# A change to a kernel

A Trainium2 kernel in raw Bass. Each change is traced through the code before it is run; then its result is given, and at the end why.

## The inputs

The reference program's inputs, by name, type and shape:

~~~text
L0_attn_x: float32 [4, 1024, 128]
L0_attn_w_q: float32 [128, 128]
L0_attn_w_k: float32 [128, 128]
L0_attn_w_v: float32 [128, 128]
L0_ffn_wg: float32 [128, 8]
L0_ffn_W: float32 [8, 128, 128]
L0_ffn_b: float32 [8, 128]
L1_attn_Wu: float32 [128, 128]
L1_attn_bu: float32 [128]
L1_attn_Wv: float32 [128, 128]
L1_attn_bv: float32 [128]
L1_attn_W1: float32 [64, 64]
L1_attn_b1: float32 [64]
L1_attn_W2: float32 [64, 64]
L1_attn_b2: float32 [64]
L1_attn_W3: float32 [64, 128]
L1_attn_b3: float32 [128]
L1_attn_Wo: float32 [128, 128]
L1_attn_bo: float32 [128]
L1_ffn_Wg: float32 [128, 8]
L1_ffn_W1: float32 [8, 128, 256]
L1_ffn_b1: float32 [8, 256]
L1_ffn_W2: float32 [8, 256, 128]
L1_ffn_b2: float32 [8, 128]
~~~

## The kernel

This version passes the check below. Parts that the changes do not touch are left out, as marked.

~~~python
from contextlib import ExitStack
import numpy as np
import concourse.bass as bass
from concourse import mybir
F32 = mybir.dt.float32
BF16 = mybir.dt.bfloat16
I32 = mybir.dt.int32
ALU = mybir.AluOpType
ACT = mybir.ActivationFunctionType
X = mybir.AxisListType.X
P = 128
D = 128
B, L = 4, 1024
T = B * L
NT = T // P
# ... lines 16 to 139 left out
PAIRS1 = TILES1 // 2
# ... lines 141 to 172 left out
        vu = [("vu", k) for k in range(len(VU_ORDER))]
        return (vu[:5] + [("t", 2 * B - 2), ("t", 2 * B - 1)] + vu[5:8] + [("g", B - 1)] + vu[8:12] + [("rc", 2)] + vu[12:]
                + [("fw", c) for c in range(NC)])
    if FORWARD_AT[1] <= r < FORWARD_AT[1] + NC // 2:
        return [("fw", NC + 2 * (r - FORWARD_AT[1]) + u) for u in range(2)]
    for h in range(HALF):
        at = INVERSE_AT[h]
        if at <= r < at + NC // 2:
            return [("inv", NC * h + 2 * (r - at) + u) for u in range(2)]
        k = r - BACK_AT[h]
        if 0 <= k <= 4:
            return ([("yt", 4 * h + k)] if k < 4 else []) + ([("wo", 4 * h + k - 1)] if k else [])
    return []
def two_layer_kernel(nc, x_in, cst_in, rope_in, fw_in, iv_in, pe_in, wqk_in, wvg_in, w0_in, b0_in,
                     fsmall_in, wv_in, wu_in, wg1_in, bvuo_in, wo_in,
                      w12_in, out):
    ctx = ExitStack()
    with ctx:
        def sb(name, shape, dt=F32):
            return ctx.enter_context(nc.sbuf_tensor(name, shape, dt))
        def ps(name, shape):
            return ctx.enter_context(nc.psum_tensor(name, shape, F32))
        def sem(name):
            return ctx.enter_context(nc.semaphore(name))
        slots0 = nc.dram_tensor("slots0", (SLOTS0, ROWW), F32, kind="Internal").ap()
        slots1 = nc.dram_tensor("slots1", (SLOTS1, ROWW), F32, kind="Internal").ap()
        moe0 = nc.dram_tensor("moe0", (T, D), F32, kind="Internal").ap()
        moe1 = nc.dram_tensor("moe1", (2 * T, D), F32, kind="Internal").ap()
        xres = sb("xres", [P, NT, D])
        row = sb("row", [P, NT, ROWW])
        xT = sb("xT", [P, T])
        cst = sb("cst", [P, NCONST])
        identb = sb("identb", [P, P], BF16)
        beforeb = sb("beforeb", [P, P], BF16)
        maskb = sb("maskb", [P, P], BF16)
        onesb = sb("onesb", [P, P], BF16)
        w0 = sb("w0", [P, E, D])
        bias = sb("bias", [P, NBIAS])
        biasb = sb("biasb", [P, NBIAS], BF16)
        pickb = sb("pickb", [P, P], BF16)
        w12 = sb("w12", [P, E, W_COLS])
        ring = sb("ring", [P, W_RING * W_COLS])
        wv = sb("wv", [P, D])
        wu = sb("wu", [P, D])
        wg1 = sb("wg1", [P, E])
        wo = sb("wo", [P, D])
        mats = sb("mats", [P, NC, 4, P])
        hspec = sb("hspec", [P, NC, 2, D])
        hspec0 = sb("hspec0", [P, 2, 2, D])
        pair_w = [ring[:, 2 * n * W_COLS:2 * (n + 1) * W_COLS].rearrange("p (n h) -> p n h", h=W_COLS) for n in range(RING_PAIRS)]
        stats = sb("stats", [P, NT, 6])
        mv = sb("mv", [P, NT, 2])
        rstd = sb("rstd", [P, NT])
        veps = sb("veps", [P, NT])
        nbias = veps
        xs = sb("xs", [P, UNROLL, ROWW])
# ... lines 229 to 238 stand in the diff
        m2 = sb("m2", [P, NT])
        best = sb("best", [P, NT])
        gate0 = sb("gate0", [P, NT])
        gate1 = sb("gate1", [P, NT])
        gate2 = sb("gate2", [P, NT])
        em2 = sb("em2", [P, NT])
        slot0 = sb("slot0", [P, NT], I32)
        slot1 = sb("slot1", [P, NT], I32)
        slot2 = sb("slot2", [P, NT], I32)
        cnt_i = sb("cnt_i", [P, E], I32)
        cnt_t = sb("cnt_t", [P, E], I32)
        ntile = sb("ntile", [P, E])
        ctile = sb("ctile", [P, E])
        base = sb("base", [P, E])
        ones8 = sb("ones8", [P, E])
        ecnt = sb("ecnt", [1, TILES1H])
        expert = sb("expert", [1, TILES1], I32)
        WORK = 17408
        work = sb("work", [P, WORK])
        place = [0]
        def part(n, shape=None, **kw):
            a = work[:, place[0]:place[0] + n]
            place[0] += n
            assert place[0] <= WORK
            return a.rearrange(shape, **kw) if shape else a
        rope = part(2 * L, "p (a m) -> p a m", a=2)
        wqk = part(4 * D, "p (a e) -> p a e", a=4)
        wvg = part(VGW)
        vsb = part(NT * D, "p (i d) -> p i d", d=D)
        negmax = part(NT)
        rsum = part(NT)
        rrec = part(NT)
        y0 = part(J * D, "p (j d) -> p j d", d=D)
        qk = [part(2 * L, "p (a m) -> p a m", a=2) for _ in range(2)]
        rtmp = part(2 * 512, "p (a m) -> p a m", a=2)
        prob = [part(L) for _ in range(2)]
        pT = [part(L, "p (j q) -> p j q", q=P) for _ in range(2)]
        hx, ht, hg, pe_sb = (w12[:, :, :].rearrange("p e h -> p (e h)")[:, n * L:(n + 1) * L] for n in range(4))
        y0_groups = [y0, *(ring[:, n * J * D:(n + 1) * J * D].rearrange("p (j d) -> p j d", d=D) for n in range(2)), y0]
        fw_small = ring[:, 0:2 * FO + D + 2]
        filt_v, filt_spec = ys, hspec
        filt_pm = hx.rearrange("p (a j w) -> p a j w", a=2, w=D)
        filt_ej = ht[:, 0:4 * D].rearrange("p (s x w) -> p s x w", s=2, w=D)
        filt_uv = hg[:, 0:4 * D].rearrange("p (s a w) -> p s a w", s=2, w=D)
        f1w, f2w = fw_small[0:FO, 0:FO], fw_small[0:FO, FO:2 * FO]
        f3w = fw_small[0:FO + 1, 2 * FO:2 * FO + D]
        f1b, f2b = fw_small[0:FO, 2 * FO + D:2 * FO + D + 1], fw_small[0:FO, 2 * FO + D + 1:2 * FO + D + 2]
        place[0] = 0
        uu = part(NT * D, "p (i d) -> p i d", d=D)
        vv = [part(J * W, "p (j w) -> p j w", w=W) for _ in range(HALF)]
        spec0 = part(NC * 2 * W)
        spec = [a.rearrange("p (c a w) -> p c a w", a=2, w=W) for a in (spec0, xT[:, :])]
        yT = spec0
        moe_back = [xT[:, n * 1024:(n + 1) * 1024].rearrange("p (i k d) -> p i k d", k=2, d=D) for n in range(NT // 8)]
        moe_back_a = [row[:, HT * b:HT * (b + 1), :].rearrange("p i w -> p (i w)")[:, 0:2 * J * D]
                      .rearrange("p (i k d) -> p i k d", k=2, d=D) for b in range(2)]
# ... lines 295 to 303 left out
        S = [ps(f"psS{n}", [P, 2, 512]) for n in range(2)]
        TP = [ps(f"psT{n}", [P, 512]) for n in range(2)]
        O = [ps(f"psO{n}", [P, 512]) for n in range(2)]
        SB = [S[0][:, 0, :], S[0][:, 1, :], S[1][:, 0, :], S[1][:, 1, :]]
# ... lines 308 to 385 left out
        o_done = sem("o_done")
# ... lines 387 to 390 left out
        e_y = [sem(f"e_y{l}") for l in range(2)]
# ... lines 392 to 394 left out
        e_ha = sem("e_ha")
# ... lines 396 to 410 left out
        b_full = sem("b_full")
        b_free = sem("b_free")
        conv_done = sem("conv_done")
        yt_full = sem("yt_full")
        yt_free = sem("yt_free")
        wo_full = sem("wo_full")
        wo_done = sem("wo_done")
        back_a_loaded = [sem(f"back_a_loaded{b}") for b in range(2)]
        back_loaded = [sem(f"back_loaded{n}") for n in range(NT // 8)]
        gated2 = sem("gated2")
        sums_a = sem("sums_a")
        out_a = sem("out_a")
        out_ready = sem("out_ready")
        stored = sem("stored")
        issued = sem("issued")
        T_USES, O_USES = [], []
        for n in range(NT):
            T_USES += [("p", n, c) for c in range((n % J + 4) // 4)]
            if n == FILT_RADIX_AT - 1:
                T_USES += [("h", 0), ("h", 1)]
            if n in (FILT_DFT_AT, FILT_DFT_AT + 1):
                T_USES += [("f", 2 * (n - FILT_DFT_AT) + u) for u in range(2)]
            if n:
                O_USES.append(("o", n - 1))
            T_USES += [("x", e) for e in expert0_at(n)]
            O_USES += [("y", e) for e in expert0_at(n - 1)]
            if gates_at(n):
                g = GATES_AT.index(n)
                T_USES += [("t", 2 * g), ("t", 2 * g + 1)]
                O_USES.append(("g", g))
            if n == COUNTS_AT:
                O_USES.append(("c", 1))
        O_USES.append(("o", NT - 1))
        T_AT = {use: u for u, use in enumerate(T_USES)}
        O_AT = {use: u for u, use in enumerate(O_USES)}
        SECOND = [n for n in range(NT) if n % J >= 4]
        def t_bank(*use):
            return TP[T_AT[use] % 2]
        def o_bank(*use):
            return O[O_AT[use] % 2]
        def pt_full_at(n, c):
            return sum(use[0] == "p" for use in T_USES[:T_AT[("p", n, c)] + 1])
        def wait_emptied(eng, uses, u):
            if u < 2:
                return
            kind, n, *c = uses[u - 2]
            if kind == "p":
                eng.wait_ge(*((pt_dve, SECOND.index(n) + 1) if c[0] else (pt_act, n + 1)))
            elif kind == "c":
                eng.wait_ge(rt, routing_step(n - 1, R1_CUM))
            else:
                if kind == "t":
                    n += 2 * B
                if kind == "h":
                    n = 4 * n + 3
                eng.wait_ge({"h": filt_v_done, "x": e_xT[0], "f": fs_free, "t": tr_free, "g": lg1_done, "o": o_done, "y": e_ys[0]}[kind], n + 1)
        C_USES = [use for r in range(PRELUDE, PAIRS1) for use in conv_at(r)]
        C_AT = {use: u for u, use in enumerate(C_USES)}
        def c_bank(*use):
            return SB[C_AT[use] % 4]
        def wait_c_emptied(eng, *use):
            if C_AT[use] < 4:
                return
            kind, n = C_USES[C_AT[use] - 4]
            if kind == "rc":
                eng.wait_ge(rt, routing_step(n - 1, R1_CUM))
            else:
                done = {"vu": uv_taken, "t": tr_free, "g": lg1_done, "fw": x_free, "inv": b_free, "yt": yt_free, "wo": wo_done}
                eng.wait_ge(done[kind], n + 1 + (2 * B if kind == "t" else 0))
        S_USES = [("pr", 0), ("pr", 1), ("s", 0)]
        for n in range(NT):
            for b, h in projections_at(n):
                S_USES += [("pr", 4 * b + 2 * h + u) for u in range(2)]
            if n + 1 < NT:
                S_USES.append(("s", n + 1))
            if n in FILT_AT:
                S_USES.append(("f", FILT_AT.index(n)))
        LAST_S, seen = {}, {}
        for use in S_USES:
# ... lines 490 to 495 stand in the diff
            tt, stt = eng.tensor_tensor, eng.scalar_tensor_tensor
            def did(ins):
                ins.then_inc(steps, 1)
                count[0] += 1
                return count[0]
            def after(step):
                eng.wait_ge(steps, step)
            p_, m_ = pm_[:, 0], pm_[:, 1]
            if count[0]:
                after(count[0])
            s1 = did(tt(p_, v[:, 0:4], v[:, 4:8], ALU.add))
            yield
            s2 = did(tt(m_, v[:, 0:4], v[:, 4:8], ALU.subtract))
            yield
            after(s1)
            did(tt(a[:, 1], p_[:, 0:2], p_[:, 2:4], ALU.subtract))
            yield
            s4 = did(tt(uv_[:, 0], p_[:, 0:2], p_[:, 2:4], ALU.add))
            yield
            after(s2)
            did(tt(uv_[:, 1, 0], m_[:, 1], m_[:, 3], ALU.subtract))
            yield
            s8 = did(tt(uv_[:, 1, 1], m_[:, 1], m_[:, 3], ALU.add))
            yield
            after(s4)
            did(tt(a[:, 0, 0], uv_[:, 0, 0], uv_[:, 0, 1], ALU.add))
            yield
            did(tt(a[:, 0, 1], uv_[:, 0, 0], uv_[:, 0, 1], ALU.subtract))
            yield
            s11 = did(stt(ej_[:, 0], m_[:, 2:4], RC, v[:, 0:2], ALU.mult, ALU.add))
            yield
            s12 = did(stt(ej_[:, 1], p_[:, 2:4], RC, v[:, 4:6], ALU.mult, ALU.add))
            yield
            after(s8)
            did(stt(a[:, 2], uv_[:, 1], RC, m_[:, 0:3:2], ALU.mult, ALU.add))
            yield
            s10 = did(stt(a[:, 3], uv_[:, 1], -RC, m_[:, 0:3:2], ALU.mult, ALU.add))
            yield
            after(s12)
            did(stt(v[:, 0:2], m_[:, 2:4], -RC, v[:, 0:2], ALU.mult, ALU.add))
            yield
            s14 = did(stt(v[:, 4:6], p_[:, 2:4], -RC, v[:, 4:6], ALU.mult, ALU.add))
            yield
            after(s10)
            did(stt(uv_[:, 0, 0], ej_[:, 1, 1], -TAU, ej_[:, 0, 1], ALU.mult, ALU.add))
            yield
            s16 = did(stt(uv_[:, 0, 1], ej_[:, 0, 1], TAU, ej_[:, 1, 1], ALU.mult, ALU.add))
            yield
            after(s14)
            did(stt(uv_[:, 1, 0], v[:, 1], -TAU, v[:, 5], ALU.mult, ALU.subtract))
            yield
            s18 = did(stt(uv_[:, 1, 1], v[:, 5], -TAU, v[:, 1], ALU.mult, ALU.add))
            yield
            after(s16)
            did(stt(a[:, 4], uv_[:, 0], TC, ej_[:, :, 0], ALU.mult, ALU.add))
# ... lines 551 to 648 left out
        def _(pool):
# ... lines 650 to 683 left out
            def send_back(l, n, dst, bound):
# ... lines 685 to 687 left out
                pool.indirect_dma_start(
                    dst[:, :], bass.IndirectOffsetOnAxis(ap=row_slots[l][m][:, D:ROWW].bitcast(I32), axis=0),
                    ys[:, n % UNROLL, :], None, bounds_check=bound, oob_is_err=False,
# ... lines 691 to 736 left out
            for p in range(PAIRS1):
# ... lines 738 to 744 left out
        def _(act):
# ... lines 746 to 750 left out
            def take_transposes(k0):
                for u in range(2):
                    act.wait_ge(tr_full, k0 + u + 1)
                    act.activation(xT[:, 512 * ((k0 + u) % 8):512 * ((k0 + u) % 8) + 512], TP[u][:, :],
                                   ACT.Copy).then_inc(tr_free, 1)
            def take_values(g):
                take_transposes(2 * g)
                for u in range(4):
# ... lines 759 to 761 left out
                    pv = O[n % 2][:, 0:2 * VGW].rearrange("p (i w) -> p i w", w=VGW)
# ... lines 763 to 842 left out
                                   w12[:, bass.ds(e, 1), :].rearrange("p e h -> p (e h)"), ACT.Copy).then_inc(e_w, 1)
            exp_rows(0)
            for n in range(NT):
                take_pt(n)
                if n + 1 < NT:
                    exp_rows(n + 1)
                if n in FILT_AT:
                    act.wait_ge(filt_loaded, 32)
                    filter_layer(FILT_AT.index(n))
                if n - 1 in FILT_AT:
                    filter_tanh(FILT_AT.index(n - 1))
                if n == FILT_RADIX_AT - 1:
                    filter_values()
                if n in (FILT_DFT_AT, FILT_DFT_AT + 1):
                    for u in range(2):
                        filter_spectrum(2 * (n - FILT_DFT_AT) + u)
                if n == FILT_DFT_AT + 2:
                    filter_class0()
                if 0 <= n - SPLIT_AT < 2 * len(PARTS) and (n - SPLIT_AT) % 2 == 0:
                    split_bias((n - SPLIT_AT) // 2)
                for g, part in NORM_AT.get(n, []):
                    norm_rows(g, part)
                if gates_at(n):
                    g = GATES_AT.index(n)
                    for u in (2 * g, 2 * g + 1):
                        take_transposed(u, t_bank("t", u))
                    take_gates(g, o_bank("g", g))
                if n == COUNTS_AT - 1:
                    routing_exp(0)
                if n == COUNTS_AT:
                    second_exp(0)
                for e in expert0_at(n):
                    act.wait_ge(e_t[0], e + 1)
                    if e >= 2:
                        act.wait_ge(e_y[0], e - 1)
                    act.activation(xsT0[e % 2], t_bank("x", e)[:, :], ACT.Copy).then_inc(e_xT[0], 1)
            def take_projection(u):
                act.wait_ge(uvg_full, u + 1)
                if u == 8:
                    act.wait_ge(y0_used, NT)
                unit = VU_ORDER[u]
                q = unit % 8
                b, j = divmod(4 * q, J)
                o = vv[b // 2][:, j:j + 4, (b % 2) * D:(b % 2 + 1) * D] if unit < 8 else uu[:, 4 * q:4 * q + 4, :]
                act.activation(o, c_bank("vu", u).rearrange("p (t d) -> p t d", d=D), ACT.Copy).then_inc(uv_taken, 1)
            def take_inverse(v):
                act.wait_ge(b_full, v + 1)
                act.activation(spec[v // NC][:, v % NC, :, :].rearrange("p a w -> p (a w)"),
                               c_bank("inv", v), ACT.Copy).then_inc(b_free, 1)
            def take_y(q):
                act.wait_ge(yt_full, q + 1)
                act.activation(yT[:, 512 * q:512 * q + 512], c_bank("yt", q), ACT.Copy).then_inc(yt_free, 1)
            def take_rows(p):
                act.wait_ge(e_t[1], p + 1)
                if p >= 2:
                    act.wait_ge(e_h, p - 1)
# ... lines 899 to 913 stand in the diff
                        take_projection(k)
                    if kind == "t":
                        take_transposed(k, c_bank("t", k))
                    if kind == "g":
                        take_gates(k, c_bank("g", k))
                        routing_exp(1)
                    if kind == "rc":
                        second_exp(1)
                    if kind == "inv":
# ... lines 923 to 932 stand in the diff
                    i = HT + 4 * m + t
                    last = act.activation(moe_back[m][:, t, 1, :], moe_back[m][:, t, 1, :], ACT.Copy,
                                          scale=gate2[:, i:i + 1])
                last.then_inc(gated2, 1)
        @block.tensor
        def _(pe):
            def mm(o, lhsT, rhs, start=True, stop=True):
                return pe.matmul(o, lhsT, rhs, start=start, stop=stop)
            def transpose_tokens(k):
                for u in range(2):
                    n = 2 * k + u
                    if n >= 2:
                        pe.wait_ge(tr_free, n - 1)
                    for q in range(4):
                        i = 4 * (n % 8) + q
                        pe.wait_ge(xn_done, NT * (k // B) + i + 1)
                        last = pe.transpose(TP[u][:, q * P:(q + 1) * P], row[:, i, 0:D], ident)
                    last.then_inc(tr_full, 1)
            def values_and_gates(g):
                for u in range(4):
                    n = 4 * g + u
                    pe.wait_ge(tr_free, 2 * g + u // 2 + 1)
                    if n >= 2:
                        pe.wait_ge(vg_free, n - 1)
                    for q in range(2):
                        i = 2 * n + q
                        last = mm(O[n % 2][:, q * VGW:(q + 1) * VGW], xT[:, i * P:(i + 1) * P], wvg)
                    last.then_inc(vg_full, 1)
            def routing_counts(k, bank):
                half = k - 1 if k else None
                pe.wait_ge(rt, routing_step(half, R1_OH) if k else R0_OH)
                n = E * (HT if k else NT)
                mm(bank[:, 0:n], beforeb[:, :], one_hots(half))
                mm(bank[:, n:2 * n], onesb[:, :], one_hots(half)).then_inc(rt_mm, 1)
            def filter_layer(k):
                if k:
                    pe.wait_ge(f_dve, 2 * k)
                if k < 2:
                    wait_scores_bank(("f", k))
                    for h in range(2):
                        r = (pe_sb[0:FO, :], hg[0:FO, :])[k][:, 512 * h:512 * h + 512]
                        last = mm(S[0][0:FO, h, :], (f1w, f2w)[k], r)
                else:
                    pe.wait_ge(twos_done, 1)
                    for j in range(J):
                        if j % 4 == 0:
                            wait_emptied(pe, T_USES, T_AT[("h", j // 4)])
                        last = mm(t_bank("h", j // 4)[:, (j % 4) * P:(j % 4) * P + P], hg[0:FO + 1, j * P:(j + 1) * P], f3w)
                last.then_inc(f_full, 1)
            def dft(o, a, c, s):
                for n in range(2):
                    mm(o[n], mats[:, c, 2 * n, :], a[:, 0, :], stop=False)
                    last = mm(o[n], mats[:, c, 2 * n + 1, :], a[:, 1, :], start=False)
                last.then_inc(s, 1) if s else None
            def filter_spectrum(u):
                pe.wait_ge(fw_loaded, 16)
# ... lines 989 to 993 left out
            def project(b, h):
                for u in (2 * h, 2 * h + 1):
# ... lines 996 to 998 left out
                    for a in range(2):
                        last = mm(slot[:, a, :], wqk[:, 2 * (u % 2) + a, :],
                                  xT[:, b * L + 512 * (u // 2):b * L + 512 * (u // 2) + 512])
                    last.then_inc(pr_full, 1)
            def scores(n):
# ... lines 1004 to 1007 left out
                for c in range((i + 4) // 4):
                    w = min(512, (i + 1) * P - 512 * c)
                    diagonal = c == i // 4
                    last = mm(S[n % 2][:, c, 0:w], q, qk[b % 2][:, 1, 512 * c:512 * c + w], stop=not diagonal)
                    if diagonal:
                        last = mm(S[n % 2][:, c, w - P:w], identb[:, :], maskb[:, :], start=False)
                last.then_inc(s_full, 1)
            def wait_scores_bank(use):
                before = LAST_S[use]
                if before is not None:
                    kind, n = before
                    pe.wait_ge(*{"pr": (rope_mul, 2 * n + 2), "s": (exp_done, n + 1), "f": (f_act, 3 * n + 1)}[kind])
# ... lines 1020 to 1028 left out
            def weigh_values(n):
# ... lines 1030 to 1032 left out
                for j in range(i + 1):
                    if j == 4:
                        pe.wait_ge(pt_dve, SECOND.index(n) + 1)
                    last = mm(o_bank("o", n)[:, 0:D], pT[n % 2][:, j, :], vsb[:, b * J + j, :], start=j == 0, stop=j == i)
# ... lines 1037 to 1042 left out
            def gates(g, bank):
                pe.wait_ge(l1_w_loaded, 16 * N_L1W)
                for i in range(J * g, J * g + J):
                    pe.wait_ge(tr_free, 2 * B + i // 4 + 1)
                    last = mm(bank[:, (i % J) * E:(i % J) * E + E], xT[:, i * P:(i + 1) * P], wg1[:, :])
# ... lines 1048 to 1055 left out
            def expert0_out(e):
# ... lines 1057 to 1059 left out
                for t in range(GROUP):
                    last = mm(o_bank("y", e)[:, t * D:(t + 1) * D], xsT0[e % 2][:, t * P:(t + 1) * P], w0[:, e, :])
                last.then_inc(e_y[0], 1)
# ... lines 1063 to 1074 left out
            routing_counts(0, O[0])
# ... lines 1076 to 1106 left out
                    routing_counts(1, o_bank("c", 1))
            weigh_values(NT - 1)
            def bias_of_four_tiles(o, at):
                mm(o.rearrange("p (t d) -> p t d", d=D), pickb[0:96, :],
                   biasb[0:96, at:at + D].unsqueeze(1).to_broadcast([96, 4, D]), stop=False)
            def project_vu(u):
                wait_c_emptied(pe, "vu", u)
                unit = VU_ORDER[u]
                o = c_bank("vu", u)
                bias_of_four_tiles(o, (BV_AT, BU_AT)[unit // 8])
                for t in range(4):
                    i = 4 * (unit % 8) + t
                    last = mm(o[:, t * D:(t + 1) * D], xT[:, i * P:(i + 1) * P], (wv, wu)[unit // 8][:, :], start=False, stop=t == 3)
                last.then_inc(uvg_full, 1)
            pe.wait_ge(exp_done, NT)
            pe.wait_ge(split_done, len(PARTS))
            pe.wait_ge(pick_done, 4)
            def forward(u):
                if u % NC == 0:
                    pe.wait_ge(rad, RAD_F * (u // NC + 1))
                pe.wait_ge(*((mats_loaded[u % NC], 32) if u >= NC else (fw_loaded, 16)))
                wait_c_emptied(pe, "fw", u)
                o = c_bank("fw", u)
                dft([o[:, 0:W], o[:, W:2 * W]], spec[u // NC][:, u % NC, :, :], u % NC, x_full)
            def inverse(v):
                hf, c = divmod(v, NC)
                pe.wait_ge(y_ready, v + 1)
                pe.wait_ge(mats_loaded[c], (16, 48)[hf])
                wait_c_emptied(pe, "inv", v)
                o = c_bank("inv", v)
                dft([o[:, 0:W], o[:, W:2 * W]], spec[hf][:, c, :, :], c, b_full)
            def transpose_y(q):
                if q % 4 == 0:
                    pe.wait_ge(conv_done, 2 * (q // 4) + 2)
                wait_c_emptied(pe, "yt", q)
                for t in range(4):
                    b, j = divmod(4 * q + t, J)
                    last = pe.transpose(c_bank("yt", q)[:, t * P:(t + 1) * P],
                                        vv[b // 2][:, j, (b % 2) * D:(b % 2 + 1) * D], ident)
                last.then_inc(yt_full, 1)
            def project_y(q):
                pe.wait_ge(yt_free, q + 1)
                wait_c_emptied(pe, "wo", q)
                bias_of_four_tiles(c_bank("wo", q), BO_AT)
                for t in range(4):
                    i = 4 * q + t
                    o = c_bank("wo", q)[:, t * D:(t + 1) * D]
                    last = mm(o, yT[:, i * P:(i + 1) * P], wo[:, :], start=False, stop=t == 3)
                last.then_inc(wo_full, 1)
            def expert_rows(p):
                if p:
                    pe.wait_ge(e_xT[1], p)
                for t in range(2):
                    n = 2 * p + t
                    pe.wait_ge(xs_loaded[n % RING[1]], turn(1, n))
                    last = pe.transpose(TP[0][:, t * P:(t + 1) * P], row_slots[1][n % RING[1]][:, 0:D], ident)
# ... lines 1163 to 1174 stand in the diff
                if p >= 2:
                    pe.wait_ge(e_ys[1], p - 1)
                else:
                    pe.wait_ge(o_done, NT)
# ... lines 1179 to 1191 stand in the diff
                    if kind == "t":
                        wait_c_emptied(pe, "t", k)
                        transpose_norms(k, c_bank("t", k))
                    if kind == "g":
                        wait_c_emptied(pe, "g", k)
                        gates(k, c_bank("g", k))
                    if kind == "rc":
                        wait_c_emptied(pe, "rc", k)
                        routing_counts(k, c_bank("rc", k))
                    if kind == "fw":
                        forward(k)
                    if kind == "inv":
                        inverse(k)
                    if kind == "yt":
# ... lines 1206 to 1215 stand in the diff
            def norm_stats(k):
                g = k % B
                if k < B:
                    dve.wait_ge(x_loaded[g], 16)
                for i in range(J * g, J * g + J):
                    dve.bn_stats(stats[:, i, :], xres[:, i, :]).then_inc(stats_done, 1)
                dve.wait_ge(stats_done, J * (k + 1))
                for i in range(J * g, J * g + J):
                    dve.bn_aggr(mv[:, i, :], stats[:, i, :]).then_inc(aggr_done, 1)
            def norm_rows(k, a=0, n=J):
                g = k % B
                dve.wait_ge(rstd_done, J * k + a + n)
                for i in range(J * g + a, J * g + a + n):
                    ts(row[:, i, 0:D], xres[:, i, :], mv[:, i, 0:1], rstd[:, i:i + 1], ALU.subtract,
                       ALU.mult).then_inc(xn_done, 1)
            def filter_cubic(k):
                dve.wait_ge(f_act, 3 * k + 2)
                stt(ht[0:FO, :], ht[0:FO, :], 1.0, hx[0:FO, :], ALU.add, ALU.mult).then_inc(f_dve, 1)
            def filter_gelu(k):
                dve.wait_ge(f_act, 3 * k + 3)
                stt(hg[0:FO, :], hg[0:FO, :], 1.0, hx[0:FO, :], ALU.add, ALU.mult).then_inc(f_dve, 1)
            n_rt = [0]
            def rstep(ins):
                ins.then_inc(rt, 1)
                n_rt[0] += 1
                yield
                dve.wait_ge(rt, n_rt[0])
            def best_expert(half, n):
                src, rel, score = logits(half), table(REL, half), table(SCORE, half)
                yield from rstep(dve.tensor_reduce(m1[:, 0:n], ei(src), X, ALU.max))
                yield from rstep(tt(rel[:, :, :], src[:, :, :], over_e(m1, n), ALU.subtract))
                yield from rstep(stt(score[:, :, :], rel[:, :, :], 0.0, over_i("rank", n), ALU.is_ge, ALU.mult))
                yield from rstep(dve.tensor_reduce(best[:, 0:n], ei(score), X, ALU.max))
                yield from rstep(tt(table(OH1, half)[:, :, :], score[:, :, :], over_e(best, n), ALU.is_equal))
            def inverse_sum(half, n, gate):
                yield from rstep(dve.tensor_reduce(best[:, 0:n], ei(table(EXPL, half)), X, ALU.add))
                yield from rstep(dve.reciprocal(gate, best[:, 0:n]))
            def earlier_tokens(k, half, n, bank):
                cum, score = flat(table(CUM, half)), flat(table(SCORE, half))
                dve.wait_ge(rt_mm, k + 1)
                before, total = bank[:, 0:E * n], bank[:, E * n:2 * E * n]
                yield from rstep(dve.tensor_tensor_scan(cum, col("carry_half" if k else "carry"), total, 0.0, ALU.mult, ALU.add))
                yield from rstep(tt(score, cum, total, ALU.subtract))
                yield from rstep(tt(score, score, before, ALU.add))
            def routing0():
                oh1, oh2, score = table(OH1), table(OH2), table(SCORE)
                yield from best_expert(None, NT)
                yield from rstep(dve.tensor_copy(one_hots(), flat(oh1)))
                assert n_rt[0] == R0_OH
                dve.wait_ge(rt_exp, 1)
                yield from inverse_sum(None, NT, gate0[:, :])
                yield from earlier_tokens(0, None, NT, O[0])
                assert n_rt[0] == R0_CUM
                yield from rstep(stt(flat(oh2), flat(score), float(CAP), flat(oh1), ALU.is_lt, ALU.mult))
                yield from rstep(tt(score[:, :, :], score[:, :, :], over_i("e_cap"), ALU.add))
                yield from rstep(stt(flat(score), flat(score), -FAR, flat(oh2), ALU.add, ALU.mult))
# ... lines 1272 to 1438 left out
            def attention_row(n):
                dve.wait_ge(o_full, n + 1)
                dve.wait_ge(rrec_done, n + 1)
                stt(xres[:, n, :], o_bank("o", n)[:, 0:D], rrec[:, n:n + 1], xres[:, n, :], ALU.mult,
                    ALU.add).then_inc(o_done, 1)
            def expert0_bias(e):
# ... lines 1445 to 1447 left out
                dve.wait_ge(e_y[0], e + 1)
                tt(ys[:, GROUP * (e % 2):GROUP * (e % 2 + 1), :], o_bank("y", e)[:, :].rearrange("p (t d) -> p t d", d=D),
                   y0[:, e, :].unsqueeze(1).to_broadcast([P, GROUP, D]), ALU.add).then_inc(e_ys[0], 1)
            def add_experts(i):
                g, j = divmod(i, J)
                dve.wait_ge(y0_loaded[g], 16)
                dve.wait_ge(o_done, i + 1)
# ... lines 1455 to 1508 left out
                    norm_rows(2 * B - 1, 0, J // 2)
                    add_tiles(NT - 2, NT - 1)
            attention_row(NT - 1)
            add_tiles(NT - 1, NT)
            norm_rows(2 * B - 1, J // 2, J // 2)
            def product(u):
                hf, c = divmod(u, NC)
                dve.wait_ge(x_full, u + 1)
                if u:
                    dve.wait_ge(y_ready, u)
                t_ = prod
                for a in range(2):
                    shape, x_ = ([P, 2, 2, D], "p (a b d) -> p a b d") if c == 0 else ([P, 4, D], "p (a d) -> p a d")
                    kw = dict(a=2, d=D) if c == 0 else dict(d=D)
                    h_ = hspec0[:, a, :, :].unsqueeze(2) if c == 0 else hspec[:, c, a, :].unsqueeze(1)
                    o_ = t_[a].rearrange("p a w -> p (a w)").rearrange(x_, **kw)
                    tt(o_, c_bank("fw", u).rearrange(x_, **kw), h_.to_broadcast(shape), ALU.mult).then_inc((pmul, x_free)[a], 1)
                dve.wait_ge(pmul, u + 1)
                dve.wait_ge(x_free, u + 1)
                y = spec[hf][:, c]
                tt(y[:, 0], t_[0][:, 0], t_[1][:, 1], ALU.subtract)
                tt(y[:, 1], t_[0][:, 1], t_[1][:, 0], ALU.add).then_inc(y_ready, 1)
            def radix_back(hf):
                dve.wait_ge(y_ready, NC * (hf + 1))
                dve.wait_ge(b_free, NC * (hf + 1))
                yield from radix_inverse(spec[hf], vv[hf])
                for b in range(2 * hf, 2 * hf + 2):
                    v_ = vv[hf][:, :, (b % 2) * D:(b % 2 + 1) * D]
                    tt(v_, v_, uu[:, J * b:J * b + J, :], ALU.mult).then_inc(conv_done, 1)
                    yield
            def first_sums():
                for b in range(2):
                    dve.wait_ge(back_a_loaded[b], 16)
                    dve.wait_ge(wo_done, 4)
                    for k, gate in enumerate((gate1, gate2)):
                        if k:
                            dve.wait_ge(sums_a, 2 * J * b + J)
                        for j in range(J):
                            i = J * b + j
                            stt(xres[:, i, :], moe_back_a[b][:, j, k, :], gate[:, i:i + 1], xres[:, i, :], ALU.mult,
                                ALU.add).then_inc(sums_a, 1)
                            yield
            def radix_passes():
                dve.wait_ge(uv_taken, 4)
                yield from radix_forward(dve, rad, n_rad, vv[0], spec[0], pm, ej, uv)
                dve.wait_ge(uv_taken, 16)
                yield from radix_forward(dve, rad, n_rad, vv[1], spec[1], pm, ej, uv)
                for hf in range(HALF):
                    yield from radix_back(hf)
            def add_y(q):
                dve.wait_ge(wo_full, q + 1)
                r_ = xres[:, 4 * q:4 * q + 4, :]
                tt(r_, c_bank("wo", q).rearrange("p (t d) -> p t d", d=D), r_, ALU.add).then_inc(wo_done, 1)
            def expert1_out(p):
                m = 2 * p % UNROLL
                for n in (2 * p, 2 * p + 1):
# ... lines 1565 to 1571 stand in the diff
            take(passes, RADIX_FIRST)
            take(second_routing, R1_OH)
            take(passes, RAD_F - RADIX_FIRST)
            finish(second_routing)
            dve.wait_ge(hspec_done, 4)
            for c in range(NC):
                product(c)
# ... lines 1579 to 1590 stand in the diff
            assert next(passes, None) is None
            finish(sums)
            for m in range(NT // 8):
                dve.wait_ge(back_loaded[m], 16)
                q = NT // 8 + m
                r_ = xres[:, 4 * q:4 * q + 4, :]
                for t in range(4):
                    i = 4 * q + t
                    last = stt(xres[:, i, :], moe_back[m][:, t, 0, :], gate1[:, i:i + 1], xres[:, i, :], ALU.mult, ALU.add)
                last.then_inc(out_a, 1)
                dve.wait_ge(out_a, m + 1)
                dve.wait_ge(gated2, m + 1)
                tt(r_, r_, moe_back[m][:, :, 1, :], ALU.add).then_inc(out_ready, 1)
def kernel(**inputs):
    import concourse.bacc as bacc
    from concourse.bass_utils import run_bass_kernel_spmd
    a = {k: np.asarray(v) for k, v in inputs.items()}
    fw, iv = dft_matrices()
    wq, wk = a["L0_attn_w_q"], a["L0_attn_w_k"]
    swap = np.arange(D) ^ 1
    args = {
        "x": a["L0_attn_x"],
        "cst": constants(),
        "rope": rope_tables(),
        "fw": fw,
        "iv": iv,
        "pe": position_table(),
        "wqk": np.concatenate([wq.T, wq[swap].T, wk.T, wk[swap].T], 1),
        "wvg": np.concatenate([a["L0_attn_w_v"].T, a["L0_ffn_wg"]], 1),
        "w0": a["L0_ffn_W"].transpose(2, 0, 1),
        "b0": a["L0_ffn_b"],
        "fsmall": np.concatenate([
            np.pad(np.concatenate([a["L1_attn_W1"], a["L1_attn_W2"]], 1), ((0, 1), (0, 0))),
            np.concatenate([a["L1_attn_W3"], a["L1_attn_b3"][None]], 0),
            np.pad(np.stack([a["L1_attn_b1"], a["L1_attn_b2"]], 1), ((0, 1), (0, 0)))], 1),
        "wv": a["L1_attn_Wv"],
        "wu": a["L1_attn_Wu"],
        "wg1": a["L1_ffn_Wg"],
        "bvuo": np.concatenate([a["L1_attn_bv"], a["L1_attn_bu"], a["L1_attn_bo"]]),
        "wo": a["L1_attn_Wo"],
        "w12": np.concatenate([
            a["L1_ffn_W1"],
            a["L1_ffn_b1"].reshape(E, 2, P).transpose(0, 2, 1),
            a["L1_ffn_W2"].reshape(E, 2, P, D).transpose(0, 2, 1, 3).reshape(E, P, 2 * D),
            np.broadcast_to(a["L1_ffn_b2"][:, None, :], (E, P, D))], 2),
    }
    nc = bacc.Bacc("TRN2", target_bir_lowering=False, num_devices=1, dynamic_dma_scratch_size=4096)
    arrays, aps = {}, []
    for name, v in args.items():
        v = np.ascontiguousarray(v)
        arrays[f"in_{name}"] = v
        aps.append(nc.dram_tensor(f"in_{name}", v.shape, mybir.dt.from_np(v.dtype), kind="ExternalInput").ap())
    aps.append(nc.dram_tensor("out", (B, L, D), F32, kind="ExternalOutput").ap())
    two_layer_kernel(nc, *aps)
    return run_bass_kernel_spmd(nc, [arrays], core_ids=[0]).results[0]["out"]
~~~

## The check

Each version is built for the chip and then run in the instruction-level simulator with its race detector on. The run must end, and the outputs must be finite and agree with the reference within bounds. A version can fail by a data race, a semaphore race, a deadlock, NaN or inf, wrong values, a read of memory that it has not written, or a refusal by the build. The simulator fills memory that was never written with NaN and refuses most reads of bytes that still belong to an earlier tile.

## Change 1, to the kernel above

~~~diff
--- before.py
+++ after.py
@@ -229,10 +229,10 @@
         ys = sb("ys", [P, UNROLL, D])
         xsT = sb("xsT", [P, 2, 2 * P])
         tables = sb("tables", [P, 6, E, NT])
-        hT = sb("hT", [P, 4, P])
+        hT = sb("hT", [P, 2, 4, P])
         late = sb("late", [P, GROUP * P])
         ecmp = late[0:1, 0:TILES1H * E].rearrange("p (n e) -> p n e", e=E)
-        xsT0 = [hT[:, :, :].rearrange("p f q -> p (f q)"), late[:, :]]
+        xsT0 = [hT[:, 0, :, :].rearrange("p f q -> p (f q)"), late[:, :]]
         lg = sb("lg", [P, E, NT])
         ohb = sb("ohb", [P, E, NT], BF16)
         m1 = sb("m1", [P, NT])
@@ -490,6 +490,10 @@
             slot = {"s": use[1] % 2, "pr": (use[1] + 1) % 2, "f": 0}[use[0]]
             LAST_S[use] = seen.get(slot)
             seen[slot] = use
+        def hidden_bank(p):
+            return (TP[1], O[1])[p % 2]
+        def out_bank(p):
+            return O[0][:, 2 * D * (p % 2):2 * D * (p % 2 + 1)]
         def wait_sent_back(eng, l, n):
             eng.wait_ge(sent_back[n % RING[l]], turn(l, n))
         def radix_forward(eng, steps, count, v, a, pm_, ej_, uv_):
@@ -899,15 +903,18 @@
                 act.activation(xsT[:, p % 2, :], TP[0][:, 0:2 * P], ACT.Copy).then_inc(e_xT[1], 1)
             def hidden(p):
                 act.wait_ge(e_h, p + 1)
-                if p:
-                    act.wait_ge(e_y[1], p)
+                if p >= 2:
+                    act.wait_ge(e_y[1], p - 1)
                 for k in range(4):
-                    last = act.activation(hT[:, k, :], TP[1][:, k * P:(k + 1) * P], ACT.Relu,
+                    last = act.activation(hT[:, p % 2, k, :], hidden_bank(p)[:, k * P:(k + 1) * P], ACT.Relu,
                                           bias=pair_w[p % RING_PAIRS][:, k // 2, B1_AT + k % 2:B1_AT + k % 2 + 1])
                 last.then_inc(e_ha, 1)
             act.wait_ge(y0_used, (B - 1) * J)
             for r in range(PRELUDE, PAIRS1):
+                if 0 <= r + 1 < PAIRS1:
+                    hidden(r + 1)
                 if 0 <= r + 2 < PAIRS1:
+                    take_rows(r + 2)
                     copy_weights(r + 2)
                 for kind, k in conv_at(r):
                     if kind == "vu":
@@ -923,10 +930,6 @@
                         take_inverse(k)
                     if kind == "yt":
                         take_y(k)
-                if 0 <= r + 1 < PAIRS1:
-                    hidden(r + 1)
-                if 0 <= r + 2 < PAIRS1:
-                    take_rows(r + 2)
             for m in range(NT // 8):
                 act.wait_ge(back_loaded[m], 16)
                 for t in range(4):
@@ -1163,12 +1166,14 @@
                 last.then_inc(e_t[1], 1)
             def expert_hidden(p):
                 pe.wait_ge(e_xT[1], p + 1)
-                if p:
-                    pe.wait_ge(e_ha, p)
+                if p >= 2:
+                    pe.wait_ge(e_ha, p - 1)
+                else:
+                    pe.wait_ge(o_done, NT)
                 pe.wait_ge(e_w, 2 * p + 2)
                 for t in range(2):
                     for f in range(2):
-                        last = mm(TP[1][:, (2 * t + f) * P:(2 * t + f + 1) * P],
+                        last = mm(hidden_bank(p)[:, (2 * t + f) * P:(2 * t + f + 1) * P],
                                   pair_w[p % RING_PAIRS][:, t, f * P:(f + 1) * P], xsT[:, p % 2, t * P:(t + 1) * P])
                 last.then_inc(e_h, 1)
             def expert_out(p):
@@ -1179,13 +1184,15 @@
                 pe.wait_ge(e_ha, p + 1)
                 for t in range(2):
                     we = pair_w[p % RING_PAIRS][:, t, W2_AT:B2_AT]
-                    o = O[p % 2][:, t * D:(t + 1) * D]
-                    mm(o, hT[:, 2 * t, :], we[:, 0:D], stop=False)
-                    last = mm(o, hT[:, 2 * t + 1, :], we[:, D:2 * D], start=False)
+                    o = out_bank(p)[:, t * D:(t + 1) * D]
+                    mm(o, hT[:, p % 2, 2 * t, :], we[:, 0:D], stop=False)
+                    last = mm(o, hT[:, p % 2, 2 * t + 1, :], we[:, D:2 * D], start=False)
                 last.then_inc(e_y[1], 1)
             for r in range(PRELUDE, PAIRS1):
-                if 0 <= r:
-                    expert_out(r)
+                if 0 <= r + 1 < PAIRS1:
+                    expert_hidden(r + 1)
+                if 0 <= r + 2 < PAIRS1:
+                    expert_rows(r + 2)
                 for kind, k in conv_at(r):
                     if kind == "vu":
                         project_vu(k)
@@ -1206,10 +1213,8 @@
                         transpose_y(k)
                     if kind == "wo":
                         project_y(k)
-                if 0 <= r + 1 < PAIRS1:
-                    expert_hidden(r + 1)
-                if 0 <= r + 2 < PAIRS1:
-                    expert_rows(r + 2)
+                if 0 <= r:
+                    expert_out(r)
         @block.vector
         def _(dve):
             tt, stt, ts = dve.tensor_tensor, dve.scalar_tensor_tensor, dve.tensor_scalar
@@ -1565,7 +1570,7 @@
                     if n >= UNROLL:
                         wait_sent_back(dve, 1, n - UNROLL)
                 dve.wait_ge(e_y[1], p + 1)
-                tt(ys[:, m:m + 2, :], O[p % 2][:, 0:2 * D].rearrange("p (t d) -> p t d", d=D),
+                tt(ys[:, m:m + 2, :], out_bank(p).rearrange("p (t d) -> p t d", d=D),
                    pair_w[p % RING_PAIRS][:, :, B2_AT:W_COLS], ALU.add).then_inc(e_ys[1], 1)
             passes, sums = radix_passes(), first_sums()
             second_routing = routing1(1, c_bank("rc", 2))
@@ -1579,12 +1584,12 @@
             for r in range(PAIRS1):
                 pieces = RADIX_AT.get(r, 0)
                 take(passes, pieces // 2)
-                expert1_out(r)
                 for kind, k in conv_at(r):
                     if kind == "fw":
                         product(k)
                     if kind == "wo":
                         add_y(k)
+                expert1_out(r)
                 take(passes, pieces - pieces // 2)
                 if r >= SUM_AT:
                     take(sums, SUM_PIECES)
~~~

### Trace

1. Hunks in diff order.
- `hT` grows from `[P, 4, P]` to `[P, 2, 4, P]`; `xsT0[0]` becomes `hT[:, 0]`.
- New `hidden_bank(p)` = `TP[1]` or `O[1]`; new `out_bank(p)` = `O[0]` columns 0:256 for even p, 256:512 for odd p.
- ACT `hidden`: wait on `e_y[1]` relaxed to `p - 1`; reads `hidden_bank(p)`, writes `hT[:, p % 2]`.
- ACT loop: `hidden(r + 1)` and `take_rows(r + 2)` move ahead of `copy_weights(r + 2)` and the conv work.
- PE `expert_hidden`: `e_ha` wait relaxed to `p - 1`; `o_done >= NT` for p < 2; writes `hidden_bank(p)`.
- PE `expert_out`: writes `out_bank(p)`, reads `hT[:, p % 2]`.
- PE loop: hidden and rows first, conv work, `expert_out(r)` last.
- DVE `expert1_out`: reads `out_bank(p)`, and moves after `product` and `add_y` of round r.

2. Space. `hT` goes from 4·128·4 = 2048 to 4096 bytes per partition. Lines 16 to 139 hold `ROWW`, `W_COLS`, `NCONST`, `UNROLL` and others, so the total cannot be formed. No PSUM tensor is added. `xsT0[0]` is still 512 columns at the start of `hT`.

3. `hT` slots. Is a slot overwritten while PE reads it? `hidden(p)` writes slot p % 2, whose last reader is `expert_out(p - 2)`, which raises `e_y[1]` to p − 1. For p = 2 the wait is `e_y[1] >= 1`, met by `expert_out(0)`, the reader of slot 0; for p = 7 it is 6, met by `expert_out(5)`, slot 1. The read side is `pe.wait_ge(e_ha, p + 1)` in `expert_out`. Slot 1 is first written by `hidden(1)` before `expert_out(1)` reads it. As `xsT0[0]`, slot 0 was read by `expert0_out` matmuls; `hidden(0)` waits `e_h >= 1`, a later matmul, and the Trainium skill (PSUM — Partial Sum Buffer) states that matmuls start and complete in program order. Closed by `act.wait_ge(e_y[1], p - 1)`.

4. Hidden banks. p = 0 writes `TP[1]`, p = 1 `O[1]`, p = 2 `TP[1]`. The previous reader of the bank is `hidden(p - 2)`, whose last activation raises `e_ha` to p − 1, the value PE waits for. While ACT reads `TP[1]` for p, PE writes `O[1]` for p + 1: different banks. For p = 1, `O[1]` was last used in the attention phase: uses alternate `O_AT[use] % 2`, the last is `("o", NT - 1)`, read by `attention_row(31)`, which raises `o_done` to 32; the earlier DVE reads precede it in that queue. The new `pe.wait_ge(o_done, NT)` covers it.

5. Cycle among the moved calls? Take round r = 3 (valid if `PAIRS1` > 5).
- PE `expert_hidden(4)` waits `e_xT[1] >= 5` (ACT `take_rows(4)`, round 2), `e_ha >= 3` (`hidden(2)`, round 1), `e_w >= 10` (`copy_weights(4)`, round 2).
- PE `expert_rows(5)` waits `e_xT[1] >= 5`, round 2.
- ACT `hidden(4)` waits `e_h >= 5` (PE, start of round 3) and `e_y[1] >= 3` (`expert_out(2)`, end of round 2).
- ACT `take_rows(5)` waits `e_t[1] >= 6` and `e_h >= 4`, both early in PE round 3 or before.
- PE `expert_out(3)` waits `e_ys[1] >= 2` (DVE round 1) and `e_ha >= 4` (ACT round 2).
- DVE `expert1_out(3)` waits `e_y[1] >= 4`, after its conv work; PE's conv work of round 3 precedes `expert_out(3)`.
All these point to an earlier round or an earlier place in the round. At the start, ACT round −2 now runs `take_rows(0)` before any conv work of that round, needing PE `expert_rows(0)`, which needs `xs_loaded`, which rests on routing. If the rows of pair 0 need the routing of `("rc", 2)` and it sits in the same round, `take_gates` would come too late. `PRELUDE`, the round of the prelude list and the bodies of `copy_weights` and the loop that loads the rows are left out, so this is not settled by the printed lines. The added `o_done >= NT` depends only on `weigh_values(NT - 1)`, issued earlier.

6. Accumulation bits in `O[0]`. Each group is `mm(..., stop=False)` with start, then `start=False`, back to back. A start clears the written-bits of the whole bank but not the data. No group is left open when another starts: t = 0 finishes before t = 1, and p before p + 1. The half that DVE has yet to read keeps its values. No wrong sums come from here.

7. Bank `O[0]` shared by consecutive pairs. `O = [ps(f"psO{n}", [P, 512]) ...]` is 512 fp32 = 2 KiB per partition, one bank. `out_bank(0)` is bytes 0:1024, `out_bank(1)` bytes 1024:2048, all 128 partitions. Before the change pair p used `O[p % 2]`, two banks. The guard in `expert_out` is unchanged:
`if p >= 2: pe.wait_ge(e_ys[1], p - 1)` else `pe.wait_ge(o_done, NT)`.
`expert1_out(p)` raises `e_ys[1]` to p + 1.
- p = 1: PE waits `o_done >= 32` and `e_ha >= 2`; nothing waits for DVE's read of pair 0 in columns 0:256.
- p = 2: waits `e_ys[1] >= 1`, the read of pair 0; DVE's read of pair 1 in 256:512 is unguarded.
- last p: the same, one short.
The bytes are disjoint, but the Trainium skill (PSUM — Partial Sum Buffer) states that two engines on one bank and quadrant at once collide even at different addresses, and that guarding is by bank, not by address.

8. Does another chain order `expert1_out(r)` before `expert_out(r + 1)`? PE round r + 1 waits on `e_xT[1]`, `e_ha`, `e_w`, `xs_loaded` and conv semaphores.
- `hidden(r + 1)` waits only on PE counts.
- `copy_weights` reuses a ring pair that DVE reads; its wait is left out. The copy PE needs in round r + 1 is `copy_weights(r + 2)`, issued in ACT round r, with `RING_PAIRS` unknown. With a ring of two it would need `e_ys[1] >= r + 1`, since `expert1_out(r)` reads `pair_w[r % 2]`; the printed lines do not show such a wait.
- Conv waits `y_ready`, `x_free`, `wo_done`, `conv_done` come from `product`, `add_y` and the radix pieces. After the move, `product` and `add_y` of round r precede `expert1_out(r)`, and `wait_c_emptied` looks four uses back. In rounds where `conv_at` returns `[]`, PE has no DVE wait except `e_ys[1] >= r`.
No printed line orders the DVE read of one half against the PE write of the other half.

9. Weighing. Slots of `hT`, the hidden banks and the accumulation bits close. The SBUF total and the prelude order rest on unseen lines and carry no finding. The printed fault is step 7: PE writes `O[0]` for pair p + 1 while DVE's read of the same bank for pair p is unordered, first at pairs 0 and 1, and again every round in which no other wait orders them. The forecast is a data race in the form of a PSUM bank conflict on `O[0]`.

Verdict before the run: it fails with a data race (chance of passing: 24 in 100).

### Result

The version failed with a data race.

~~~text
PsumBankConflict: PSUM bank conflict (core 0): PE WRITE(psO0) and the earlier DVE READ(psO0) both use PSUM bank 6, partitions 0-31, and nothing orders them: the earlier instruction is DVE instruction #574 and engine PE is only synchronized with DVE instructions through #568.
Prior Instruction I-7034 : DVE TensorTensor wait:S[e_y1]>=1 out=[dt.float32@ys_set:[[1024, 128], [1, 256]]] in=[dt.float32@psO0_set:[[512, 128], [1, 256]], dt.float32@ring_set+514:[[3852, 128], [642, 2], [1, 128]]] op=AluOpType.add  update:S[e_ys1]++1
Current Instruction I-4985 :  PE Matmult wait:S[e_ha]>=2 out=[dt.float32@psO0_set+256:[[512, 128], [1, 128]]] in=[dt.float32@ring_set+1542:[[3852, 128], [1, 128]], dt.float32@hT_set+512:[[1024, 128], [1, 128]]] start_tensor_calc=True stop_tensor_calc=False tile_size=(128, 128) tile_position=(0, 0) 
~~~

## Trying a fix

Step 7 found this fault: I-7034 is `expert1_out(0)` reading `psO0`; I-4985 is `expert_out(1)` writing `psO0_set+256` after `S[e_ha]>=2`. With one output bank, pair p needs `e_ys[1] >= p`; `p - 1` suited two banks.

~~~diff
--- before.py
+++ after.py
@@ -1178,6 +1178,6 @@
                 last.then_inc(e_h, 1)
             def expert_out(p):
-                if p >= 2:
-                    pe.wait_ge(e_ys[1], p - 1)
+                if p:
+                    pe.wait_ge(e_ys[1], p)
                 else:
                     pe.wait_ge(o_done, NT)
~~~

Each DVE read of `O[0]` now precedes the next pair's matmuls, and `o_done` still guards pair 0. The added edge runs from DVE round p - 1 to the end of PE round p, so the printed waits close no cycle. The run reached pair 1, so the start of the moved order gets through. The left-out Pool loop, with its sends, and later weight reuse could still hide a second fault; that risk seems small. Chance of passing: 87 in 100.

The patched version passed the check.

The run confirms that ordering each pair's matmuls after DVE's read of the previous pair cures the fault, and that the moved loops end in the simulator; the patched version was not run on a chip. It gives up the overlap of `expert_out(p)` with `expert1_out(p - 1)`. `out_bank` is another place to mend, at the cost of a second bank. The left-out Pool loop could only be guessed at.

## Why change 1 failed

The deciding rule is in the message and in the Trainium skill (PSUM — Partial Sum Buffer): two engines on one bank and quadrant need ordering even at disjoint columns. Before the change `O[p % 2]` gave neighbouring pairs separate banks, so a wait for pair p − 2 was enough.

By that page a chip is harmed when the two accesses overlap in time: `PSUM_COLLISION`, status 1004, and wrong data read (not run).

The trace in hindsight. Step 7 decided it. One remark in step 5 is false: `o_done >= NT` does not depend only on `weigh_values(NT - 1)`, since `attention_row` also waits on `rrec_done`; this did not affect the forecast. Step 9's "again every round" is not shown by the run, whose message reports pairs 0 and 1 only. Step 8 rested on the left-out `copy_weights` and an unknown `RING_PAIRS`; the message's ring stride 3852 = 6·642 gives likely three pairs. Step 2's space doubt is settled: the version built. Step 5's prelude doubt rested on left-out lines; the patched version keeps that loop order and ends in the simulator.

To carry over. When a double buffer moves from two PSUM banks into two column halves of one bank, recheck the producer's wait: one that looks two uses back leaves the neighbour's read in the same bank unordered, unless another chain of waits orders it.
